# Stage x start-up: order of the input loads, placement of the latent-weight split, and the mask matmul in the first pair's scores

A Trainium2 kernel in raw Bass, reviewed for correctness before it was run.

## The reference

~~~python
import numpy as np
import jax
import jax.numpy as jnp
def _softmax(x, axis=-1):
    return jax.nn.softmax(x, axis=axis)
def _gelu(x):
    return jax.nn.gelu(x, approximate=True)
def _silu(x):
    return jax.nn.silu(x)
def _sigmoid(x):
    return jax.nn.sigmoid(x)
def _layernorm(x, axis=-1, eps=1e-05):
    m = jnp.mean(x, axis=axis, keepdims=True)
    v = jnp.var(x, axis=axis, keepdims=True)
    return (x - m) / jnp.sqrt(v + eps)
def _scatter_add(tgt, idx, src, axis=0):
    return tgt.at[idx].add(src)
def _segment_sum(src, seg, n):
    return jax.ops.segment_sum(src, seg, n)
kernel_name = 'mk_perceiver_d1_seqx_r4_199f71'
def setup_inputs(seed: int=0):
    np.random.seed(seed)
    _w = jnp.asarray
    def _rec_inputs():
        import jax
        import jax.numpy as jnp
        _rk = jax.random.key(seed)
        x = -0.000125 + 0.9999 * jax.random.normal(jax.random.fold_in(_rk, 1), (32, 64, 512), jnp.float32)
        _lenS = 64 - jax.random.randint(jax.random.fold_in(_rk, 7), (32,), 0, max(1, 64 // 4) + 1, jnp.int32)
        _lenS2 = 256 - jax.random.randint(jax.random.fold_in(_rk, 8), (32,), 0, max(1, 256 // 4) + 1, jnp.int32)
        _ctx_2048P = jax.random.normal(jax.random.fold_in(_rk, 11), (32, 16, 512), jnp.float32)
        _ctx_2048c = jax.random.dirichlet(jax.random.fold_in(_rk, 511), 0.3 * jnp.ones((16,), jnp.float32), (32, 256))
        _ctx_2048t = jnp.einsum('bsk,bkd->bsd', _ctx_2048c, _ctx_2048P)
        _ctx_2048t = _ctx_2048t * jax.lax.rsqrt(jnp.mean(jnp.square(_ctx_2048t)) + 1e-12) * 0.953939
        ctx_2048 = -0.000514642 + 1.00011 * (_ctx_2048t + 0.3 * jax.random.normal(jax.random.fold_in(_rk, 611), (32, 256, 512), jnp.float32))
        _validS = jnp.arange(64)[None, :] < _lenS[:, None]
        _validS2 = jnp.arange(256)[None, :] < _lenS2[:, None]
        _causal = jnp.tril(jnp.ones((64, 64), dtype=bool))
        mask_BxS2_bk0 = jnp.logical_not(jnp.broadcast_to(_validS2[:, :], (32, 256)))
        return (x, ctx_2048, mask_BxS2_bk0)
    x, ctx_2048, mask_BxS2_bk0 = _rec_inputs()
    def _L0_xattn_setup():
        import jax, jax.numpy as jnp
        import numpy as np
        key = jax.random.key(seed)
        k1, k2, k3 = jax.random.split(key, 3)
        B, S, D, M = (8, 512, 512, 128)
        hidden_states = jax.random.normal(k1, (B, S, D), dtype=jnp.float32)
        memory_tokens = jax.random.normal(k2, (B, M, D), dtype=jnp.float32)
        memory_mask = jax.random.randint(k3, (B, M), 0, 2).astype(jnp.bool_)
        return {'hidden_states': hidden_states, 'memory_tokens': memory_tokens, 'memory_mask': memory_mask}
    _L0_xattn_all = _L0_xattn_setup()
    _L0_xattn_in = {k: v for k, v in _L0_xattn_all.items() if k in ()}
    del _L0_xattn_all
    def _L0_attn_setup():
        import jax, jax.numpy as jnp
        import numpy as np
        import math
        B, S, HID = (1, 512, 512)
        H, QLR, KVLR = (16, 384, 128)
        NOPE, ROPE, VD = (128, 64, 128)
        QKD = NOPE + ROPE
        def rmsnorm(x, w, eps=1e-06):
            v = jnp.mean(x * x, axis=-1, keepdims=True)
            return w * (x * jax.lax.rsqrt(v + eps))
        def rope_tables(seq_len, dim):
            inv_freq = 1.0 / 10000.0 ** (jnp.arange(0, dim, 2, dtype=jnp.float32) / dim)
            t = jnp.arange(seq_len, dtype=jnp.float32)[:, None]
            freqs = t * inv_freq[None, :]
            freqs = jnp.concatenate([freqs, freqs], axis=-1)
            return (jnp.cos(freqs), jnp.sin(freqs))
        def rotate_half(x):
            x1, x2 = jnp.split(x, 2, axis=-1)
            return jnp.concatenate([-x2, x1], axis=-1)
        key = jax.random.key(seed)
        ks = jax.random.split(key, 8)
        s = 0.02
        return {'x': jax.random.normal(ks[0], (B, S, HID), jnp.float32), 'wq_a_w': jax.random.normal(ks[1], (QLR, HID), jnp.float32) * s, 'wq_a_b': jnp.zeros((QLR,), jnp.float32), 'q_norm_w': jnp.ones((QLR,), jnp.float32), 'wq_b_w': jax.random.normal(ks[2], (H * QKD, QLR), jnp.float32) * s, 'wq_b_b': jnp.zeros((H * QKD,), jnp.float32), 'wkv_a_w': jax.random.normal(ks[3], (KVLR + ROPE, HID), jnp.float32) * s, 'wkv_a_b': jnp.zeros((KVLR + ROPE,), jnp.float32), 'kv_norm_w': jnp.ones((KVLR,), jnp.float32), 'wkv_b_w': jax.random.normal(ks[4], (H * (NOPE + VD), KVLR), jnp.float32) * s, 'wo_w': jax.random.normal(ks[5], (HID, H * VD), jnp.float32) * s, 'wo_b': jnp.zeros((HID,), jnp.float32)}
    _L0_attn_all = _L0_attn_setup()
    _L0_attn_in = {k: v for k, v in _L0_attn_all.items() if k in ('wq_a_w', 'wq_a_b', 'q_norm_w', 'wq_b_w', 'wq_b_b', 'wkv_a_w', 'wkv_a_b', 'kv_norm_w', 'wkv_b_w', 'wo_w', 'wo_b')}
    del _L0_attn_all
    def _L0_ffn_setup():
        import jax, jax.numpy as jnp
        import numpy as np
        HID = 512
        INTER = 2048
        NEXP = 8
        TOPK = 2
        EPS = 1e-05
        def _mock_fused_moe(x, selected_experts, routing_weights, expert_weight):
            y = jnp.einsum('bsh,hd->bsd', x, expert_weight)
            scale = routing_weights.sum(axis=-1, keepdims=True)
            return y * scale
        key = jax.random.key(seed)
        ks = jax.random.split(key, 6)
        s = lambda fan_in: 1.0 / np.sqrt(fan_in)
        return {'hidden_states': jax.random.normal(ks[0], (4, 1024, HID), dtype=jnp.float32), 'gate_w': jax.random.uniform(ks[1], (HID, NEXP), jnp.float32, -s(HID), s(HID)), 'up_w': jax.random.uniform(ks[2], (HID, INTER), jnp.float32, -s(HID), s(HID)), 'down_w': jax.random.uniform(ks[3], (INTER, HID), jnp.float32, -s(INTER), s(INTER)), 'expert_weight': jax.random.normal(ks[4], (HID, HID), dtype=jnp.float32), 'ln_gamma': jnp.ones((HID,), jnp.float32), 'ln_beta': jnp.zeros((HID,), jnp.float32)}
    _L0_ffn_all = _L0_ffn_setup()
    _L0_ffn_in = {k: v for k, v in _L0_ffn_all.items() if k in ('gate_w', 'up_w', 'down_w', 'expert_weight', 'ln_gamma', 'ln_beta')}
    del _L0_ffn_all
    return {'x': x, 'ctx_2048': ctx_2048, 'mask_BxS2_bk0': mask_BxS2_bk0, 'L0_attn_wq_a_w': _L0_attn_in['wq_a_w'], 'L0_attn_wq_a_b': _L0_attn_in['wq_a_b'], 'L0_attn_q_norm_w': _L0_attn_in['q_norm_w'], 'L0_attn_wq_b_w': _L0_attn_in['wq_b_w'], 'L0_attn_wq_b_b': _L0_attn_in['wq_b_b'], 'L0_attn_wkv_a_w': _L0_attn_in['wkv_a_w'], 'L0_attn_wkv_a_b': _L0_attn_in['wkv_a_b'], 'L0_attn_kv_norm_w': _L0_attn_in['kv_norm_w'], 'L0_attn_wkv_b_w': _L0_attn_in['wkv_b_w'], 'L0_attn_wo_w': _L0_attn_in['wo_w'], 'L0_attn_wo_b': _L0_attn_in['wo_b'], 'L0_ffn_gate_w': _L0_ffn_in['gate_w'], 'L0_ffn_up_w': _L0_ffn_in['up_w'], 'L0_ffn_down_w': _L0_ffn_in['down_w'], 'L0_ffn_expert_weight': _L0_ffn_in['expert_weight'], 'L0_ffn_ln_gamma': _L0_ffn_in['ln_gamma'], 'L0_ffn_ln_beta': _L0_ffn_in['ln_beta']}
def reference(x, ctx_2048, mask_BxS2_bk0, L0_attn_wq_a_w, L0_attn_wq_a_b, L0_attn_q_norm_w, L0_attn_wq_b_w, L0_attn_wq_b_b, L0_attn_wkv_a_w, L0_attn_wkv_a_b, L0_attn_kv_norm_w, L0_attn_wkv_b_w, L0_attn_wo_w, L0_attn_wo_b, L0_ffn_gate_w, L0_ffn_up_w, L0_ffn_down_w, L0_ffn_expert_weight, L0_ffn_ln_gamma, L0_ffn_ln_beta):
    import jax
    import jax.numpy as jnp
    def _L0_xattn_ref(hidden_states, memory_tokens, memory_mask):
        import jax, jax.numpy as jnp
        import numpy as np
        B, S, D = hidden_states.shape
        scale = 1.0 / jnp.sqrt(jnp.asarray(D, hidden_states.dtype))
        scores = jnp.einsum('bsd,bmd->bsm', hidden_states, memory_tokens) * scale
        neg_inf = jnp.asarray(-1e+30, scores.dtype)
        scores = jnp.where(memory_mask[:, None, :], scores, neg_inf)
        attn = jax.nn.softmax(scores, axis=-1)
        readout = jnp.einsum('bsm,bmd->bsd', attn, memory_tokens)
        valid_b = jnp.any(memory_mask, axis=-1)
        out = jnp.where(valid_b[:, None, None], readout, jnp.zeros_like(readout))
        return out
    def _L0_attn_ref(x, wq_a_w, wq_a_b, q_norm_w, wq_b_w, wq_b_b, wkv_a_w, wkv_a_b, kv_norm_w, wkv_b_w, wo_w, wo_b):
        import jax, jax.numpy as jnp
        import numpy as np
        import math
        B, S, HID = (1, 512, 512)
        H, QLR, KVLR = (16, 384, 128)
        NOPE, ROPE, VD = (128, 64, 128)
        QKD = NOPE + ROPE
        def rmsnorm(x, w, eps=1e-06):
            v = jnp.mean(x * x, axis=-1, keepdims=True)
            return w * (x * jax.lax.rsqrt(v + eps))
        def rope_tables(seq_len, dim):
            inv_freq = 1.0 / 10000.0 ** (jnp.arange(0, dim, 2, dtype=jnp.float32) / dim)
            t = jnp.arange(seq_len, dtype=jnp.float32)[:, None]
            freqs = t * inv_freq[None, :]
            freqs = jnp.concatenate([freqs, freqs], axis=-1)
            return (jnp.cos(freqs), jnp.sin(freqs))
        def rotate_half(x):
            x1, x2 = jnp.split(x, 2, axis=-1)
            return jnp.concatenate([-x2, x1], axis=-1)
        bs, seq_len, _ = x.shape
        q = x @ wq_a_w.T + wq_a_b
        q = rmsnorm(q, q_norm_w)
        q = q @ wq_b_w.T + wq_b_b
        q = q.reshape(bs, seq_len, H, QKD)
        q_nope, q_pe = (q[..., :NOPE], q[..., NOPE:])
        kv_full = x @ wkv_a_w.T + wkv_a_b
        kv, k_pe = (kv_full[..., :KVLR], kv_full[..., KVLR:])
        cos, sin = rope_tables(seq_len, ROPE)
        cos4 = cos[None, :, None, :]
        sin4 = sin[None, :, None, :]
        q_pe = q_pe * cos4 + rotate_half(q_pe) * sin4
        k_pe = k_pe * cos[None] + rotate_half(k_pe) * sin[None]
        wkv_b = wkv_b_w.reshape(H, NOPE + VD, KVLR)
        q_nope = jnp.einsum('bshd,hdc->bshc', q_nope, wkv_b[:, :NOPE])
        kv = rmsnorm(kv, kv_norm_w)
        scores = (jnp.einsum('bshc,btc->bsht', q_nope, kv) + jnp.einsum('bshr,btr->bsht', q_pe, k_pe)) / math.sqrt(QKD)
        s_idx = jnp.arange(seq_len)
        mask = jnp.where(s_idx[None, :, None, None] >= s_idx[None, None, None, :], 0.0, -jnp.inf)
        scores = jax.nn.softmax(scores + mask, axis=-1)
        out = jnp.einsum('bsht,btc->bshc', scores, kv)
        out = jnp.einsum('bshc,hdc->bshd', out, wkv_b[:, NOPE:])
        out = out.reshape(bs, seq_len, H * VD)
        return out @ wo_w.T + wo_b
    def _L0_ffn_ref(hidden_states, gate_w, up_w, down_w, expert_weight, ln_gamma, ln_beta):
        import jax, jax.numpy as jnp
        import numpy as np
        HID = 512
        INTER = 2048
        NEXP = 8
        TOPK = 2
        EPS = 1e-05
        def _mock_fused_moe(x, selected_experts, routing_weights, expert_weight):
            y = jnp.einsum('bsh,hd->bsd', x, expert_weight)
            scale = routing_weights.sum(axis=-1, keepdims=True)
            return y * scale
        residuals = hidden_states
        logits = jnp.einsum('bsh,he->bse', hidden_states, gate_w)
        routing_weights, selected_experts = jax.lax.top_k(logits, TOPK)
        h = jnp.einsum('bsh,hi->bsi', residuals, up_w)
        h = jnp.square(jax.nn.relu(h))
        shared_out = jnp.einsum('bsi,ih->bsh', h, down_w)
        moe_out = _mock_fused_moe(hidden_states, selected_experts, routing_weights, expert_weight)
        y = shared_out + moe_out
        mu = y.mean(axis=-1, keepdims=True)
        var = jnp.mean(jnp.square(y - mu), axis=-1, keepdims=True)
        return (y - mu) * jax.lax.rsqrt(var + EPS) * ln_gamma + ln_beta
    x = x + _L0_xattn_ref(_layernorm(x, axis=-1), ctx_2048, mask_BxS2_bk0)
    x = x + _L0_attn_ref(_layernorm(x, axis=-1), L0_attn_wq_a_w, L0_attn_wq_a_b, L0_attn_q_norm_w, L0_attn_wq_b_w, L0_attn_wq_b_b, L0_attn_wkv_a_w, L0_attn_wkv_a_b, L0_attn_kv_norm_w, L0_attn_wkv_b_w, L0_attn_wo_w, L0_attn_wo_b)
    x = x + _L0_ffn_ref(_layernorm(x, axis=-1), L0_ffn_gate_w, L0_ffn_up_w, L0_ffn_down_w, L0_ffn_expert_weight, L0_ffn_ln_gamma, L0_ffn_ln_beta)
    return x
_drawn_inputs = setup_inputs
def setup_inputs(seed=0):
    import zlib
    import numpy as np
    out = dict(_drawn_inputs(seed))
    spreads = {'L0_attn_wq_a_b': (0.0, 2.0),
     'L0_attn_q_norm_w': (1.0, 0.6),
     'L0_attn_wq_b_b': (0.0, 2.0),
     'L0_attn_wkv_a_b': (0.0, 0.1),
     'L0_attn_kv_norm_w': (1.0, 0.6),
     'L0_attn_wo_b': (0.0, 0.1),
     'L0_ffn_ln_gamma': (1.0, 0.2),
     'L0_ffn_ln_beta': (0.0, 0.1)}
    factors = {'L0_attn_wq_a_w': 8.0, 'L0_attn_wq_b_w': 3.764, 'L0_ffn_up_w': 2.731}
    for name, (base, spread) in spreads.items():
        noise = np.random.default_rng([zlib.crc32(name.encode()), seed]).standard_normal(out[name].shape)
        drawn = base * np.exp(spread * noise) if base else spread * noise
        out[name] = jnp.asarray(drawn.astype(out[name].dtype))
    for name, factor in factors.items():
        out[name] = (out[name] * factor).astype(out[name].dtype)
    return out
~~~

## The kernel before

This version passed the check below.

Parts that the change does not touch are left out, as marked.

~~~python
from contextlib import ExitStack
import concourse.bass as bass
from concourse import mybir
F32 = mybir.dt.float32
F32R = mybir.dt.float32r
BF16 = mybir.dt.bfloat16
U8 = mybir.dt.uint8
U16 = mybir.dt.uint16
ALU = mybir.AluOpType
ACT = mybir.ActivationFunctionType
AX_X = mybir.AxisListType.X
P = 128
BATCH, SEQ, HID, CTX = 32, 64, 512, 256
TOK = BATCH * SEQ
PAIRS = TOK // P
KH = HID // P
HEADS, QLR, KVLR, NOPE, ROPE, VD = 16, 384, 128, 128, 64, 128
KQ = QLR // P
QKD = NOPE + ROPE
ZW = QLR + KVLR + ROPE
HP = HEADS // 2
VECTORS = HEADS + KQ
INTER, NEXP = 2048, 8
KI = INTER // P
BIG = 1e30
def mm3(nc, out, lhs, rhs, first=True, last=True):
    (lh, ll), (rh, rl) = lhs, rhs
    nc.tensor.matmul(out, lh, rl, start=first, stop=False)
    nc.tensor.matmul(out, ll, rh, start=False, stop=False)
    return nc.tensor.matmul(out, lh, rh, start=False, stop=last)
def bcast_rows(ap, rows=P):
    return ap.rearrange("(a d) -> a d", a=1).broadcast_to([rows, ap.shape[0]])
# ... lines 33 to 37 left out
BYTES = {F32: 4, F32R: 4, BF16: 2, U8: 1, U16: 2}
# ... lines 39 to 53 left out
WQ_COLS = HEADS * QKD
RAW_A, RAW_B = 2 * HEADS * P + KQ * WQ_COLS + 6 * HID, 10 * HID
OVER_X = 10
# ... lines 57 to 119 left out
class Banks:
    def __init__(self, nc, ctx):
        (self.turn0, self.free, self.score, self.prob, self.turn1, self.read, self.z0, self.z1) = (
            ctx.enter_context(nc.psum_tensor("b_" + n, [P, 512], F32))
            for n in "turn0 free score prob turn1 read z0 z1".split())
        self.ring = [self.turn0, self.free, self.score, self.prob]
def stage_x(nc, ctx, A, scratch, mem, banks, w):
    sb, pair = mem.rest, mem.rest.pair
    x_all = nc.alloc_sbuf_tensor_at("x_x_all", [P, PAIRS, HID], F32, offset=mem.x_tiles)
    RING = 4
    ctxT = mem.contexts("ctxT", [P, RING, KH, 2 * CTX])
    ctx_in = mem.contexts("ctx_in", [P, RING, KH, HID])
    ident = mem.ident
    w_hi = sb("w_hi", [P, KH, ZW], F32R)
    w_raw = nc.alloc_sbuf_tensor_at("x_w_raw", [P, KH, ZW], F32, offset=sb.at)
    w_lo = sb("w_lo", [P, KH, ZW], F32R)
    mask_u8 = sb("mask_u8", [BATCH, CTX], U8)
    picks = sb("picks", [P, PAIRS + CTX // P, P], U16)
    xn0 = sb("xn0", [P, HID])
    xnT0 = sb("xnT0", [P, KH, P])
    probs = sb("probs", [P, CTX])
    pT = sb("pT", [P, CTX // P, P])
    xn1 = sb("xn1", [P, HID])
    xnT1 = [pair("xnT1a", [P, KH, P]), pair("xnT1b", [P, KH, P])]
# ... lines 144 to 162 left out
    q_rstd = sb("q_rstd", [P, 2])
    b_turn0, b_turn1, b_score, b_prob, b_read = banks.turn0, banks.turn1, banks.score, banks.prob, banks.read
    b_z = [banks.z0, banks.z1]
    s = {n: ctx.enter_context(nc.semaphore("x_" + n)) for n in (
        "x_loaded0 x_loaded1 x_loaded2 x_loaded3 x_loaded4 x_loaded5 masks_loaded small_loaded w_loaded ctxT_first0 ctxT_first1 "
        "ctxT_loaded0 ctxT_loaded1 ctxT_loaded2 ctxT_loaded3 ctx_loaded0 ctx_loaded1 ctx_loaded2 ctx_loaded3 x1_first x1_rest "
        "z_stored0 z_stored1 pool_setup consts masks_built w_hi w_lo "
        "stats0 var0 eps0 rstd0 shift0 norm0 turned0 xT0 stats1 var1 eps1 rstd1 shift1 norm1 turned1 xT1_hi xT1_lo "
        "scored maxed exped inverted validated p_turned pT "
# ... lines 172 to 174 left out
    z_t = scratch["z"].rearrange("(t p) d -> t p d", p=P)
    mask_rows = picks[:, PAIRS:].bitcast(BF16).rearrange("p a n -> p (a n)")
    XR = 6
    QUERIES_AT = (11, 12, 12, 13, 13, 13)
    ZH = ZW // 2
# ... lines 180 to 188 left out
        eng.dma_start(z_t[p], zbuf[:, par]).then_inc(s[f"z_stored{par}"], 16)
    def sync(sp):
        def load_x(p):
            if p >= XR:
                sp.wait_ge(s[f"x_loaded{p % XR}"], 16 * (p // XR))
            sp.dma_start(x_all[:, p], x_t[p]).then_inc(s[f"x_loaded{p % XR}"], 16)
        def load_ctxT(p):
            if p >= RING:
                sp.wait_ge(s["scored"], p - RING + 1)
            sp.dma_start(ctxT[:, p % RING], A["ctx_turned"][p]).then_inc(s[f"ctxT_loaded{p % RING}"], 16)
        def load_ctx(p):
            if p >= RING:
                sp.wait_ge(s["read"], p - RING + 1)
            sp.dma_start(ctx_in[:, p % RING], A["ctx_rows"][p]).then_inc(s[f"ctx_loaded{p % RING}"], 16)
        def store_z(p, par):
            write_z(sp, p, par)
        def store_x1(first, n, done):
            sp.wait_ge(s["x1_done"], first + n)
            sp.dma_start(x1_t[first:first + n].rearrange("t p d -> p t d"), x_all[:, first:first + n]).then_inc(s[done], 16)
        def slot(p, par):
            if has(p + 6):
                load_x(p + 6)
            if has(p + 4):
                load_ctxT(p + 4)
            if has(p + 3):
                load_ctx(p + 3)
            if p == 2:
                w.load_vectors(sp)
            if p == 10:
                w.load_keys(sp)
            for c in range(w.QUERY_LOADS):
                if p == QUERIES_AT[c]:
                    w.load_queries(sp, c)
            if p == PAIRS - 3:
                store_x1(0, OVER_X, "x1_first")
            if p == PAIRS - 2:
                w.load_values(sp)
            if p == PAIRS - 1:
                sp.wait_ge(s["x1_first"], 16)
                w.load_last(sp)
                store_x1(OVER_X, PAIRS - 1 - OVER_X, "x1_rest")
        def first_ctxT(h):
            sp.dma_start(ctxT[:, 0, 2 * h:2 * h + 2], A["ctx_turned"][0, :, 2 * h:2 * h + 2]).then_inc(s[f"ctxT_first{h}"], 16)
        load_x(0)
        first_ctxT(0)
        load_x(1)
        first_ctxT(1)
        sp.dma_start(mask_u8[:], A["mask_BxS2_bk0"]).then_inc(s["masks_loaded"], 16)
        sp.wait_ge(s["pool_setup"], 2)
        sp.dma_start(picks[0:BATCH, 0:PAIRS].rearrange("p a n -> p (a n)"), A["picks"]).then_inc(s["masks_loaded"], 16)
        load_x(2)
        load_ctxT(1)
        load_ctx(0)
        load_x(3)
        load_ctxT(2)
        load_ctx(1)
        load_x(4)
        sp.dma_start(w_raw[:], A["w_latent"].rearrange("(k p) n -> p k n", p=P)).then_inc(s["w_loaded"], 16)
        load_ctxT(3)
        load_ctx(2)
        load_x(5)
        sp.dma_start(small[:], A["small"]).then_inc(s["small_loaded"], 16)
        slots(slot)
        return dict(store_z=store_z, store_x1=store_x1)
    def gpsimd(pool):
        g = nc.gpsimd
        held = pool.alloc_register("x_pool_held")
        g.memset(ident[:], 0.0).then_inc(s["pool_setup"], 1)
        g.memset(neg_half[:], -0.5).then_inc(s["consts"], 1)
        g.memset(mem.eps[:], 1e-5).then_inc(s["consts"], 1)
        pool.wait_ge(s["pool_setup"], 1)
        g.affine_select(out=ident[:], in_=ident[:], compare_op=ALU.not_equal, fill=1.0, base=0,
                        pattern=[[-1, P]], channel_multiplier=1).then_inc(s["consts"], 1)
        g.memset(picks[:].bitcast(F32), 0.0).then_inc(s["pool_setup"], 1)
        def rstd_of(k, p):
            pool.wait_ge(s["consts"], 3)
            pool.wait_ge(s[f"norm{k}"], p)
            pool.wait_ge(s[f"eps{k}"], p + 1)
            g.tensor_tensor(rstd[k][:], var_eps[k][:], neg_half[:, 0:1], ALU.pow).then_inc(s[f"rstd{k}"], 1)
            n = count(pool, held, p + 1)
            pool.wait_ge(s["consts"], 3)
            pool.wait_ge(s[f"rstd{k}"], n)
            g.tensor_scalar(shift[k][:], mean_var[k][:, 0:1], rstd[k][:], -1.0, ALU.mult, ALU.mult).then_inc(s[f"shift{k}"], 1)
        def latent_rstd(p):
            pool.wait_ge(s["q_scaled"], p)
            pool.wait_ge(s["z_kv"], p)
            pool.wait_ge(s["q_var"], 2 * (p + 1))
            g.tensor_tensor(q_rstd[:], q_var[:], neg_half[:], ALU.pow).then_inc(s["q_rstd"], 1)
        def rotate(p, par):
            k, h = zb[:, par, QLR + KVLR:ZW], ROPE // 2
            pool.wait_ge(s["small_loaded"], 16)
            pool.wait_ge(s["z_rope"], p)
            pool.wait_ge(s["z_biased"], 2 * (p + 1))
            g.tensor_tensor(rope_tmp[:, 0, :], k, cos, ALU.mult).then_inc(s["z_parts"], 1)
            g.tensor_tensor(rope_tmp[:, 1, 0:h], k[:, h:ROPE], sin[:, 0:h], ALU.mult).then_inc(s["z_parts"], 1)
            g.tensor_tensor(rope_tmp[:, 1, h:ROPE], k[:, 0:h], sin[:, h:ROPE], ALU.mult).then_inc(s["z_parts"], 1)
            pool.wait_ge(s[f"z_stored{par}"], 8 * (p - par))
            pool.wait_ge(s["z_parts"], 3 * (p + 1))
            g.tensor_tensor(zbuf[:, par, QLR + KVLR:ZW], rope_tmp[:, 0, :], rope_tmp[:, 1, :], ALU.add).then_inc(s["z_rope"], 1)
        def slot(p, par):
            if has(p + 2):
                rstd_of(0, p + 2)
            if has(p - 4):
                latent_rstd(p - 4)
                rotate(p - 4, par)
            if has(p - 1):
# ... lines 295 to 302 left out
    def scalar(act):
# ... lines 304 to 318 left out
        def exp(p):
            act.wait_ge(s["maxed"], p + 1)
            act.wait_ge(s["p_turned"], p)
            act.wait_ge(s["validated"], p)
            a.activation(probs[:], b_score[:, 0:CTX], ACT.Exp, bias=negmax[:], accum_out=esum[:]).then_inc(s["exped"], 1)
        def turned_probs(p):
            act.wait_ge(s["p_turned"], p + 1)
            act.wait_ge(s["read"], p)
            a.copy(pT[:].rearrange(flat), b_prob[:, 0:CTX]).then_inc(s["pT"], 1)
        def squares(p, par):
            act.wait_ge(s["z_biased"], 2 * (p + 1))
# ... lines 330 to 360 left out
    def vector(dve):
# ... lines 362 to 395 left out
            split(xnT1[par][1][:].rearrange(flat), b_turn1[:], xnT1[par][0][:].rearrange(flat), s["xT1_lo"])
        def maximum(p):
            dve.wait_ge(s["scored"], p + 1)
            dve.wait_ge(s["validated"], p)
            v.tensor_reduce(negmax[:], b_score[:, 0:CTX], AX_X, ALU.max, negate=True).then_inc(s["maxed"], 1)
        def validate(p):
            dve.wait_ge(s["exped"], p + 1)
            v.reciprocal(rinv[:], esum[:]).then_inc(s["inverted"], 1)
            dve.wait_ge(s["inverted"], p + 1)
            dve.wait_ge(s["maxed"], p + 1)
            dve.wait_ge(s["x1_done"], p)
            v.scalar_tensor_tensor(rvalid[:], negmax[:], BIG / 2, rinv[:], ALU.is_lt, ALU.mult).then_inc(s["validated"], 1)
        def residual(p):
            dve.wait_ge(s["read"], p + 1)
            dve.wait_ge(s["validated"], p + 1)
            v.scalar_tensor_tensor(x_all[:, p], b_read[:], rvalid[:], x_all[:, p], ALU.mult, ALU.add).then_inc(s["x1_done"], 1)
            dve.wait_ge(s["x_loaded0"], 16)
            dve.wait_ge(s["x1_done"], p + 1)
            var(1, p, x_all[:, p])
        def bias(p, par):
            for n in range(2):
                dve.wait_ge(s["small_loaded"], 16)
                dve.wait_ge(s["z_made"], 2 * p + n + 1)
                if not isinstance(p, int) or p >= 2:
                    dve.wait_ge(s["q_scaled"], p - 1)
                    dve.wait_ge(s["z_parts"], 3 * (p - 1))
                cols = slice(ZH * n, ZH * n + ZH)
                v.tensor_tensor(zb[:, par, cols], b_z[n][:, 0:ZH], qkv_b[:, cols], ALU.add).then_inc(s["z_biased"], 1)
        def slot(p, par):
            maximum(p)
            if has(p + 2):
                first_var(p + 2)
            if has(p - 4):
                latent_var(p - 4)
            if has(p - 1):
                residual(p - 1)
            if has(p - 2):
                turned1_lo(p - 2, par)
            validate(p)
            if has(p - 4):
                latent_kv(p - 4, par)
            if has(p - 3):
                bias(p - 3, 1 - par)
            if p == PAIRS - 3:
                w.columns(dve)
            if p == 2:
                dve.wait_ge(s["w_hi"], 1)
                split(w_lo[:].rearrange(flat), w_raw[:].rearrange(flat), w_hi[:].rearrange(flat), s["w_lo"])
        first_var(0)
        first_var(1)
        dve.wait_ge(s["masks_loaded"], 32)
        v.tensor_scalar(mask_rows[0:BATCH], mask_u8[:], BIG, -BIG, ALU.mult, ALU.add).then_inc(s["masks_built"], 1)
        slots(slot)
        return dict(turned1_lo=turned1_lo, latent_var=latent_var, residual=residual,
                    latent_kv=latent_kv, bias=bias)
    def tensor(pe):
        t = nc.tensor
        def turn(dst, src, n=KH):
            for k in range(n):
                last = t.transpose(dst[:, P * k:P * k + P], src[:, P * k:P * k + P], ident[:])
            return last
        def turn0(p):
            pe.wait_ge(s["norm0"], p + 1)
            pe.wait_ge(s["xT0"], p)
            turn(b_turn0, xn0).then_inc(s["turned0"], 1)
        def turn1(p):
            pe.wait_ge(s["norm1"], p + 1)
            pe.wait_ge(s["xT1_lo"], p)
            turn(b_turn1, xn1).then_inc(s["turned1"], 1)
        def project(p, par):
            (xnT1_hi, xnT1_lo) = xnT1[par]
            pe.wait_ge(s["xT1_lo"], p + 1)
            if isinstance(p, int) and p == 0:
                pe.wait_ge(s["w_lo"], 1)
            for n in range(2):
                pe.wait_ge(s["z_biased"], 2 * p)
                cols = slice(ZH * n, ZH * n + ZH)
                for k in range(KH):
                    mm = mm3(nc, b_z[n][:, 0:ZH], (xnT1_hi[:, k], xnT1_lo[:, k]), (w_hi[:, k, cols], w_lo[:, k, cols]),
                             k == 0, k == KH - 1)
                mm.then_inc(s["z_made"], 1)
        def score(p):
            pe.wait_ge(s["xT0"], p + 1)
            pe.wait_ge(s["exped"], p)
            if p:
                pe.wait_ge(s[f"ctxT_loaded{p % RING}"], 16 * (p // RING + (1 if p % RING else 0)))
            if p == 0:
                pe.wait_ge(s["masks_built"], 1)
            t.matmul(b_score[:, 0:CTX], picks[:, p].bitcast(BF16), mask_rows, start=True, stop=False)
            for k in range(KH):
                if p == 0 and k % 2 == 0:
                    pe.wait_ge(s[f"ctxT_first{k // 2}"], 16)
                for b in range(2):
                    rows = slice(SEQ * b, SEQ * b + SEQ)
                    mm = t.matmul(b_score[rows, 0:CTX], xnT0[:, k, rows], ctxT[:, p % RING, k, CTX * b:CTX * b + CTX],
                                  start=False, stop=k == KH - 1)
            mm.then_inc(s["scored"], 1)
        def read(p):
            pe.wait_ge(s["pT"], p + 1)
            pe.wait_ge(s[f"ctx_loaded{p % RING}"], 16 * (p // RING + 1))
            pe.wait_ge(s["x1_done"], p)
            chunks = CTX // P
            for c in range(chunks):
                for b in range(2):
                    rows = slice(SEQ * b, SEQ * b + SEQ)
                    mm = t.matmul(b_read[rows], pT[:, c, rows], ctx_in[:, p % RING, chunks * b + c],
                                  start=c == 0, stop=c == chunks - 1)
            mm.then_inc(s["read"], 1)
        def slot(p, par):
            score(p)
            if has(p - 1):
                read(p - 1)
            if has(p - 2):
                turn1(p - 2)
            if has(p + 1):
                turn0(p + 1)
            if has(p - 3):
                project(p - 3, 1 - par)
            pe.wait_ge(s["exped"], p + 1)
            pe.wait_ge(s["pT"], p)
            turn(b_prob, probs, CTX // P).then_inc(s["p_turned"], 1)
            if p == PAIRS - 3:
                w.turn_vectors(pe)
        pe.wait_ge(s["consts"], 3)
        turn0(0)
        slots(slot)
        return dict(read=read, project=project, turn1=turn1)
    def tiles_stored(eng):
        eng.wait_ge(s["x1_first"], 16)
        eng.wait_ge(s["x1_rest"], 32)
    def over(eng):
        for par in range(2):
            eng.wait_ge(s[f"z_stored{par}"], 8 * PAIRS)
    return dict(sync=sync, gpsimd=gpsimd, scalar=scalar, vector=vector, tensor=tensor,
                tiles_stored=tiles_stored, over=over, s=s)
def stage_m(nc, ctx, A, scratch, mem, banks, w, x):
    NP_COLS = HEADS * NOPE
    T2 = 2
    GROUPS = PAIRS // T2
    HU = 4
    UNITS = HEADS // HU
    PE_COLS = HU * ROPE
    if True:
        def sem_set(names):
            return {n: ctx.enter_context(nc.semaphore("m_" + n)) for n in names.split()}
# ... lines 541 to 546 left out
        z_loaded = ctx.enter_context(nc.semaphore("m_z_loaded"))
# ... lines 548 to 561 left out
        HB = T2 * HU
# ... lines 563 to 583 left out
        SCALE = float(QKD) ** -0.5
# ... lines 585 to 592 left out
        def runs(g, n, lag=0):
            if not isinstance(g, int):
                return True
            u = UNITS * g + n - lag
            return 0 <= u < UNITS * GROUPS
        def has_next(g):
            return not isinstance(g, int) or g + 1 < GROUPS
        def sync(sp):
# ... lines 601 to 619 left out
            def slot(g, n, u, z_read):
                swap(u)
                if n == 0:
# ... lines 623 to 626 left out
                    else:
                        z_read()
                if n == 2 and runs(g, n, UNITS):
                    store_x2(g - 1)
                    sp.wait_ge(s["x2_stored"], 16 * g)
# ... lines 632 to 667 left out
        def scalar(act):
# ... lines 669 to 701 left out
            def slot(g, n, u, values_hi):
# ... lines 703 to 705 left out
                if runs(g, n):
                    for h in range(HU):
                        q_part(n, u, h)
                if head and u == 0:
                    for j in range(3):
                        values_hi(HEADS - w.LATE + j)
                if runs(g, n, 1):
                    probs(u - 1)
                if head and u == 1:
                    for j in range(3, w.LATE):
                        values_hi(HEADS - w.LATE + j)
                if n == 3 and has_next(g):
                    for j in range(T2):
                        latent(g + 1, j)
# ... lines 720 to 722 left out
                if runs(g, n):
                    if n == 0:
                        values(g)
                    if n == 3 and has_next(g):
                        keys(g + 1)
            return dict(latent=latent, keys=keys, exp=exp,
                        groups=lambda values_hi: slots(act, lambda g, n, u: slot(g, n, u, values_hi)), q_part=q_part,
                        probs=probs, out=out)
        def vector(dve):
# ... lines 732 to 786 left out
            def slot(g, n, u, values_lo):
# ... lines 788 to 790 left out
                if runs(g, n):
                    rotate(n, u)
                if head and u == 0:
                    for j in range(3):
                        values_lo(HEADS - w.LATE + j)
                if runs(g, n, 1):
                    invert(u - 1)
                if runs(g, n, 1):
                    probs(u - 1)
                if head and u == 1:
                    for j in range(3, w.LATE):
                        values_lo(HEADS - w.LATE + j)
                if n == 3 and has_next(g):
                    for j in range(T2):
                        latent(g + 1, j)
                if n == 1 and runs(g, n, 2):
                    residual(g - 1)
                if runs(g, n, 1):
# ... lines 809 to 820 left out
        def tensor(pe):
# ... lines 822 to 838 left out
            def rope_half(g, n, u, m):
# ... lines 840 to 846 left out
                for k in range(KQ):
                    mm = mm3(nc, b_r[:, T2 * P * m:T2 * P * (m + 1)], (wq_hi[:, k, cols], wq_lo[:, k, cols]),
                             (zT_hi[:, k], zT_lo[:, k]), k == 0, k == KQ - 1)
                if m == HU // 2 - 1:
                    mm.then_inc(s["rope_made"], 1)
            def turn_scores(u):
                pe.wait_ge(s["masked"], 2 * (u + 1))
                turn(b_sc, lambda k: scT[:, P * k:P * k + P], HB // 2).then_inc(s["s_turned"], 1)
            def q_unit(g, n, u):
                if not (isinstance(u, int) and u < 2):
                    pe.wait_ge(s["oT_lo"], 2 * (u - 1))
                for h in range(HU):
                    cols = slice(NOPE * (HU * n + h), NOPE * (HU * n + h) + NOPE)
                    for k in range(KQ):
                        mm = mm3(nc, b_q[h // 2][:, 256 * (h % 2):256 * (h % 2) + 256], (wq_hi[:, k, cols], wq_lo[:, k, cols]),
                                 (zT_hi[:, k], zT_lo[:, k]), k == 0, k == KQ - 1)
                    if h % 2:
                        mm.then_inc(s["q_made"], 1)
            def turn_probs(u):
                pe.wait_ge(s["normed"], u + 1)
                turn(b_p, lambda k: e[:, 2 * k:2 * k + 2].rearrange("p b k -> p (b k)"), HB // 2).then_inc(s["p_turned"], 1)
            def project(g, n, u, j):
# ... lines 869 to 873 left out
                for h in range(HU):
                    w = HU * n + h
                    mm = mm3(nc, b_w[j][:], (oT_hi[:, h, tok], oT_lo[:, h, tok]), (wvo_hi[:, w], wvo_lo[:, w]),
                             w == 0, w == HEADS - 1)
                if j == T2 - 1:
                    mm.then_inc(s["oT_used"], 1)
            def weigh(g, u, next_q):
                pe.wait_ge(s["kv_lo"], g + 1)
# ... lines 882 to 884 left out
                for j in range(T2):
                    cols = slice(HU * SEQ * j, HU * SEQ * (j + 1))
                    for n, (kv, p) in enumerate(((kv_hi, pT_lo), (kv_lo, pT_hi), (kv_hi, pT_hi))):
                        for b in range(2):
                            rows = slice(SEQ * b, SEQ * b + SEQ)
                            mm = t_.matmul(b_q[b][:, cols], kv[rows, j], p[rows, cols], start=n == 0, stop=n == 2)
                mm.then_inc(s["pv"], 1)
            def scores(g, u):
                pe.wait_ge(s["q_done"], 4 * (u + 1))
# ... lines 894 to 897 left out
                for j in range(T2):
                    for h in range(2):
                        for b in range(2):
                            rows, tok = slice(SEQ * b, SEQ * b + SEQ), slice(SEQ * (2 * j + b), SEQ * (2 * j + b) + SEQ)
                            t_.matmul(out[h][rows, j], keys_all[:, 0, j, b], qT[:, h::2, tok], start=j == 0, stop=False)
                for j in range(T2):
                    for h in range(2):
                        for b in range(2):
                            rows, of = slice(SEQ * b, SEQ * b + SEQ), slice(SEQ * h, SEQ * h + SEQ)
                            tok = slice(SEQ * (2 * j + b), SEQ * (2 * j + b) + SEQ)
                            mm = t_.matmul(out[h][rows, j], keys_all[of, 1, j, b], qpe[of, :, tok], start=False,
                                            stop=j == T2 - 1)
                mm.then_inc(s["scored"], 1)
            def slot(g, n, u, fill_values):
                def before(lag):
                    return (g, n - lag) if n >= lag else (g - 1, n - lag + UNITS)
                head = isinstance(u, int)
                if runs(g, n):
                    q_unit(g, n, u)
                if head and u == 0:
                    for j in range(3):
                        if j == 2:
                            pe.wait_ge(s["k_done"], 1)
                        fill_values(HEADS - w.LATE + j)
                if head and u == 2:
                    pe.wait_ge(w.s["lo"], w.FILLS)
                if runs(g, n, 2):
                    project(*before(2), u - 2, 0)
                if runs(g, n, 1):
                    turn_probs(u - 1)
                if head and u == 1:
                    for j in range(3, w.LATE):
                        fill_values(HEADS - w.LATE + j)
                if n == 3 and has_next(g):
                    turn_latent(g + 1, 0)
                if runs(g, n, 2):
                    project(*before(2), u - 2, 1)
                if n == 3 and has_next(g):
                    turn_latent(g + 1, 1)
                if runs(g, n, 1):
                    weigh(before(1)[0], u - 1, runs(g, n))
                if runs(g, n):
                    scores(g, u)
                    if n == 3 and has_next(g):
                        turn_keys(g + 1)
                    ahead = (g, n + 1) if n < 3 else (g + 1, 0)
# ... lines 944 to 952 left out
class Weights:
    R = 4
    KEY_FILLS = HEADS // R * KQ
    FILLS = KEY_FILLS + HEADS
    ROPE_ROUNDS = 2
    QUERY_LOADS = 6
    RAW_LOADS = 1 + QUERY_LOADS
    LATE = 5
    def __init__(self, nc, ctx, A, mem, banks):
# ... lines 962 to 964 left out
        self.s = {n: ctx.enter_context(nc.semaphore("w_" + n)) for n in
# ... lines 966 to 977 left out
    KQ_FILLS = KQ
# ... lines 979 to 1001 left out
    def tensor(self, pe):
        t, s, mem = self.nc.tensor, self.s, self.mem
        def fill_keys(f):
# ... lines 1005 to 1010 left out
            for j in range(self.R):
                mm = t.matmul(self.bank(f)[:, NOPE * j:NOPE * j + NOPE],
                              mem.wq_raw[:, k, NOPE * (first + j):NOPE * (first + j) + NOPE],
                              mem.keys_raw[:, first + j], start=True, stop=True)
            mm.then_inc(s["filled"], 1)
        def fill_bias(x):
            pe.wait_ge(x["s"]["z_biased"], 2 * PAIRS)
            pe.wait_ge(s["cols"], 2)
            for j in range(HEADS):
                mm = t.matmul(self.banks.z1[:, j:j + 1], mem.keys_raw[:, j], self.b_col[:, j:j + 1], start=True, stop=True)
            mm.then_inc(s["biased"], 1)
        def fill_values(j):
            f = self.KEY_FILLS + j
            pe.wait_ge(s["last_loaded"], 48)
            late = f - (self.FILLS - self.LATE)
            pe.wait_ge(s["lo"], f - (self.R - 1) if late < 0 else f - late if late < 3 else f - 2)
            t.matmul(self.bank(f)[:], mem.values_raw[:, j], mem.out_raw[:, j], start=True, stop=True).then_inc(s["filled"], 1)
        return dict(fill_keys=fill_keys, fill_bias=fill_bias, fill_values=fill_values)
    def scalar(self, act):
# ... lines 1030 to 1070 left out
def stage_f(nc, ctx, A, scratch, out, mem, banks, m):
    T2 = 2
    GROUPS = PAIRS // T2
    HALF = HID // 2
    def sem_set(names):
        return {n: ctx.enter_context(nc.semaphore("f_" + n)) for n in names.split()}
# ... lines 1077 to 1090 left out
    UNITS = KI // 2
    UP_CHUNKS, DOWN_CHUNKS = UNITS, 4
# ... lines 1093 to 1104 left out
    EX_CHUNK = UP_CHUNKS
    CHUNKS = len(chunks)
    FLIGHT = 3
    w_loaded = [ctx.enter_context(nc.semaphore(f"f_w_loaded{n}")) for n in range(FLIGHT)]
    loaded_after = [16 * sum(len(chunks[d][3]) for d in range(c % FLIGHT, c + 1, FLIGHT)) for c in range(CHUNKS)]
    def later(eng, slot):
# ... lines 1111 to 1114 left out
        slot(GROUPS - 2, 0)
        slot(GROUPS - 1, 1, last=True)
    def sync(sp):
        def load_x2():
# ... lines 1119 to 1127 left out
        def second_x2():
            sp.dma_start(x2[1][:], x2_t[1]).then_inc(s["x2_loaded1"], 16)
        def slot(i, par, last=False):
            sp.wait_ge(s["out_done"], 2 * i)
            sp.dma_start(out_t[i - 1], x2[1 - par][:]).then_inc(s[f"out_stored{1 - par}"], 16)
# ... lines 1133 to 1142 left out
    def gpsimd(pool):
# ... lines 1144 to 1149 left out
        def scale_gamma(i):
            for j in range(T2):
                pool.wait_ge(s["norm1"], 2 * i + j + 1)
                g.tensor_tensor(y[:, j], y[:, j], gamma[:], ALU.mult).then_inc(s["scaled1"], 1)
        def slot(i, par, first=False, last=False):
            for n in range(UNITS):
                if first and n == 0:
                    pool.wait_ge(m["s"]["pv"], HEADS * PAIRS // 8)
                if first and n == UNITS // 2:
                    pool.wait_ge(m["s"]["oT_used"], HEADS * PAIRS // 8)
                pool.wait_ge(s["h_hi"], UNITS * i + n + 1)
                g.tensor_tensor(hT_lo[:, 2 * n:2 * n + 2].rearrange("p m n -> p (m n)"), h[:, n % 2],
                                hT_hi[:, 2 * n:2 * n + 2].bitcast(F32).rearrange("p m n -> p (m n)"),
                                ALU.subtract).then_inc(s["h_lo"], 1)
                if n == 0 and not first:
                    scale_gamma(i - 1)
                if n == 5 and not last:
                    rsqrt(0, i + 1)
            for j in range(T2):
# ... lines 1169 to 1174 left out
        def groups():
            slot(0, 0, first=True)
            later(pool, slot)
        return dict(rsqrt=rsqrt, groups=groups)
    def scalar(act):
# ... lines 1180 to 1193 left out
        def h_round(i, n):
            act.wait_ge(s["squared"], UNITS * i + n + 1)
            act.wait_ge(s["down"], 2 * i)
            a.copy(hT_hi[:, 2 * n:2 * n + 2].rearrange("p m n -> p (m n)"), h[:, n % 2]).then_inc(s["h_hi"], 1)
        def finish(i, last=False):
            for j in range(T2):
                act.wait_ge(s["sum2"], 2 * i + j + 1)
# ... lines 1201 to 1203 left out
            if not last:
                turned(i + 1, 0)
                turned(i + 1, 1)
        def slot(i, par, last=False):
            for n in range(UNITS):
                relu(i, n)
# ... lines 1210 to 1213 left out
    def vector(dve):
# ... lines 1215 to 1248 left out
        def finish(i, par):
            for j in range(T2):
                dve.wait_ge(s["scaled1"], 2 * i + j + 1)
                dve.wait_ge(s["x2_beta"], 2 * (i + 1))
                v.tensor_tensor(x2[par][:, j], x2[par][:, j], y[:, j], ALU.add).then_inc(s["out_done"], 1)
        def after_units(i, par, last=False):
            seen = count(dve, held, 2 * i + 2)
            dve.wait_ge(s["x2_loaded0"], 16)
# ... lines 1257 to 1274 left out
            if last:
                norm1(i)
                finish(i, par)
        def slot(i, par, last=False):
            for n in range(UNITS):
                square(i, n)
                if n == 0:
                    norm1(i - 1)
                if n == 1:
                    finish(i - 1, 1 - par)
                if n == 4 and not last:
                    first_var(i + 1, 1 - par)
                if n == UNITS - 1 and not last:
                    norm0(i + 1, 1 - par, 0)
            after_units(i, par, last)
        return dict(first_var=first_var, norm0=norm0, split_weights=split_weights, turned=turned, square=square,
                    after_units=after_units, groups=lambda: later(dve, slot))
    def tensor(pe):
        t = nc.tensor
        def turn(i, j, first=False):
            pe.wait_ge(s["norm0"], 2 * i + j + 1)
            if not first or j:
# ... lines 1297 to 1300 left out
        def up(i, n):
            if n == 0:
                pe.wait_ge(s["xT_lo"], 2 * (i + 1))
            if isinstance(i, int) and i == 0:
                pe.wait_ge(s["w_lo"], n + 1)
            if not isinstance(i, int) or i or n >= 2:
                pe.wait_ge(s["relu"], UNITS * i + n - 1)
            for m in range(2):
                cols = slice(P * (2 * n + m), P * (2 * n + m) + P)
                for k in range(KH):
                    mm = mm3(nc, b_u[n % 2][:, T2 * P * m:T2 * P * (m + 1)], (up_hi[:, k, cols], up_lo[:, k, cols]),
                             (xnT_hi[:, k], xnT_lo[:, k]), k == 0, k == KH - 1)
            mm.then_inc(s["up"], 1)
        def after_units(i, first=False, last=False):
            if first:
                pe.wait_ge(s["w_lo"], EX_CHUNK + 1)
            pe.wait_ge(s["weighted"], 4 * i)
            for j in range(T2):
# ... lines 1319 to 1322 left out
                for k in range(KH):
                    mm = mm3(nc, b_g[:, HALF * j:HALF * j + HALF], (xnT_hi[:, k, cols], xnT_lo[:, k, cols]),
                             (ex_hi[:, k, NEXP + HALF:], ex_lo[:, k, NEXP + HALF:]), k == 0, k == KH - 1)
                mm.then_inc(s["expert"], 1)
            if not last:
                turn(i + 1, 0)
# ... lines 1329 to 1331 left out
            for j in range(T2):
                cols = slice(P * j, P * j + P)
                pe.wait_ge(s["summed"], 2 * i)
                for n in range(KI):
                    if first and j == 0 and n % (KI // DOWN_CHUNKS) == 0:
                        pe.wait_ge(s["w_lo"], EX_CHUNK + 2 + n // (KI // DOWN_CHUNKS))
                    mm = mm3(nc, b_d[j][:], (hT_hi[:, n, cols], hT_lo[:, n, cols]), (down_hi[:, n], down_lo[:, n]),
                             n == 0, n == KI - 1)
                mm.then_inc(s["down"], 1)
                if j == 0 and not last:
                    turn(i + 1, 1)
        def slot(i, par, last=False):
            for n in range(UNITS):
                up(i, n)
# ... lines 1346 to 1348 left out
def program(nc, A, scratch, out):
    with ExitStack() as ctx:
        mem, banks = Memory(nc), Banks(nc, ctx)
        weights = Weights(nc, ctx, A, mem, banks)
        X = stage_x(nc, ctx, A, scratch, mem, banks, weights)
        M = stage_m(nc, ctx, A, scratch, mem, banks, weights, X)
        F = stage_f(nc, ctx, A, scratch, out, mem, banks, M)
        L = PAIRS - 1
        G, U = PAIRS // 2 - 1, HEADS * PAIRS // 8 - 1
# ... lines 1358 to 1557 left out
        def _(pe):
# ... lines 1559 to 1590 left out
            m["turn_probs"](U - 1)
            f["turn"](0, 0, True)
            m["project"](G, 1, U - 2, 1)
            f["turn"](0, 1, True)
            m["weigh"](G, U - 1, True)
            m["scores"](G, U)
            m["project"](G, 2, U - 1, 0)
# ... lines 1598 to 1601 left out
            f["up"](0, 1)
            m["weigh"](G, U, False)
            f["up"](0, 2)
            m["project"](G, 3, U, 0)
            m["project"](G, 3, U, 1)
            for n in range(3, F["UNITS"]):
                f["up"](0, n)
            f["after_units"](0, first=True)
            f["groups"]()
_INS = ["x", "mask_BxS2_bk0", "L0_attn_wo_b", "L0_ffn_gate_w", "L0_ffn_up_w", "L0_ffn_down_w", "L0_ffn_expert_weight", "L0_ffn_ln_gamma",
# ... lines 1612 to 1618 left out
def rope_tables_turned():
    import numpy as np
    cos, sin = rope_tables()
    return np.ascontiguousarray(np.concatenate([cos, cos], 1).T), np.ascontiguousarray(np.concatenate([-sin, -sin], 1).T)
def picks():
    import numpy as np
    one = 0x3F80
# ... lines 1626 to 1628 left out
def laid_out(inputs):
# ... lines 1630 to 1636 left out
    return {
        "small": np.concatenate([np.concatenate([np.concatenate(rope_tables(), 1)] * 2, 0), np.tile(rows, (P, 1))], 1),
        "vectors": np.concatenate([q_bias[:, 0:NOPE], np.asarray(inputs["L0_attn_q_norm_w"]).reshape(KQ, P),
                                   q_bias[:, NOPE:].reshape(HP, P)], 0),
        "ctx_rows": ctx.reshape(PAIRS, 2, 2, P, HID).transpose(0, 3, 1, 2, 4).reshape(PAIRS, P, KH, HID),
        "ctx_turned": ctx.reshape(PAIRS, 2, CTX, KH, P).transpose(0, 4, 3, 1, 2).reshape(PAIRS, P, KH, 2 * CTX),
        "w_latent": np.concatenate([inputs["L0_attn_wq_a_w"], inputs["L0_attn_wkv_a_w"]], 0).T,
        "attn_raw": np.concatenate([
# ... lines 1645 to 1649 left out
def kernel(**inputs):
# ... lines 1651 to 1658 left out
    A = {n: nc.dram_tensor(n + "_dram", a.shape, mybir.dt.from_np(a.dtype), kind="ExternalInput").ap()
         for n, a in arrays.items()}
    out = nc.dram_tensor("out_dram", (BATCH, SEQ, HID), F32, kind="ExternalOutput").ap()
    scratch = {n: nc.dram_tensor(n + "_scratch", shape, F32, kind="Internal").ap()
# ... lines 1663 to 1667 left out
~~~

## The change

The change shortens the start of stage x. The x tiles and turned contexts that the first pairs need are queued ahead of the large `w_latent` load, and both halves of the first turned context come before the second x tile. The low-part split of the latent weights moves one slot later to match the later load. For pair 0 the context matmuls now open the score accumulation and the mask matmul closes it, so the first scores can begin before the masks are built.

~~~diff
--- before.py
+++ after.py
@@ -230,24 +230,24 @@
         def first_ctxT(h):
             sp.dma_start(ctxT[:, 0, 2 * h:2 * h + 2], A["ctx_turned"][0, :, 2 * h:2 * h + 2]).then_inc(s[f"ctxT_first{h}"], 16)
         load_x(0)
         first_ctxT(0)
+        first_ctxT(1)
         load_x(1)
-        first_ctxT(1)
         sp.dma_start(mask_u8[:], A["mask_BxS2_bk0"]).then_inc(s["masks_loaded"], 16)
         sp.wait_ge(s["pool_setup"], 2)
         sp.dma_start(picks[0:BATCH, 0:PAIRS].rearrange("p a n -> p (a n)"), A["picks"]).then_inc(s["masks_loaded"], 16)
         load_x(2)
+        load_x(3)
         load_ctxT(1)
         load_ctx(0)
-        load_x(3)
+        load_x(4)
         load_ctxT(2)
         load_ctx(1)
-        load_x(4)
+        load_x(5)
+        load_ctxT(3)
         sp.dma_start(w_raw[:], A["w_latent"].rearrange("(k p) n -> p k n", p=P)).then_inc(s["w_loaded"], 16)
-        load_ctxT(3)
         load_ctx(2)
-        load_x(5)
         sp.dma_start(small[:], A["small"]).then_inc(s["small_loaded"], 16)
         slots(slot)
         return dict(store_z=store_z, store_x1=store_x1)
     def gpsimd(pool):
@@ -437,9 +437,9 @@
             if has(p - 3):
                 bias(p - 3, 1 - par)
             if p == PAIRS - 3:
                 w.columns(dve)
-            if p == 2:
+            if p == 3:
                 dve.wait_ge(s["w_hi"], 1)
                 split(w_lo[:].rearrange(flat), w_raw[:].rearrange(flat), w_hi[:].rearrange(flat), s["w_lo"])
         first_var(0)
         first_var(1)
@@ -478,18 +478,20 @@
             pe.wait_ge(s["xT0"], p + 1)
             pe.wait_ge(s["exped"], p)
             if p:
                 pe.wait_ge(s[f"ctxT_loaded{p % RING}"], 16 * (p // RING + (1 if p % RING else 0)))
-            if p == 0:
-                pe.wait_ge(s["masks_built"], 1)
-            t.matmul(b_score[:, 0:CTX], picks[:, p].bitcast(BF16), mask_rows, start=True, stop=False)
+            if p:
+                t.matmul(b_score[:, 0:CTX], picks[:, p].bitcast(BF16), mask_rows, start=True, stop=False)
             for k in range(KH):
                 if p == 0 and k % 2 == 0:
                     pe.wait_ge(s[f"ctxT_first{k // 2}"], 16)
                 for b in range(2):
                     rows = slice(SEQ * b, SEQ * b + SEQ)
                     mm = t.matmul(b_score[rows, 0:CTX], xnT0[:, k, rows], ctxT[:, p % RING, k, CTX * b:CTX * b + CTX],
-                                  start=False, stop=k == KH - 1)
+                                  start=p == 0 and k == 0, stop=p != 0 and k == KH - 1)
+            if p == 0:
+                pe.wait_ge(s["masks_built"], 1)
+                mm = t.matmul(b_score[:, 0:CTX], picks[:, p].bitcast(BF16), mask_rows, start=False, stop=True)
             mm.then_inc(s["scored"], 1)
         def read(p):
             pe.wait_ge(s["pT"], p + 1)
             pe.wait_ge(s[f"ctx_loaded{p % RING}"], 16 * (p // RING + 1))
~~~

## The check

The check is the build for the chip, then a run in the instruction-level simulator with its race detector on. The run must end, and the outputs must be finite and agree with the reference within bounds. The ways it can end:

A. it passes
B. a data race: two accesses to the same memory (SBUF, PSUM or DRAM) that nothing orders, a PSUM bank conflict among them
C. a semaphore race: a wait that different increments can meet, or an increment or clear that is not ordered with a wait and can change what the wait sees
D. deadlock or hang: instructions wait on each other for ever, whether the build finds the cycle, the simulator stops, or the run times out
E. NaN or inf turns up in an output or on the way
F. wrong values: finite, but they differ from the reference by more than the check allows
G. a read of memory that was never written or still holds another tile's data, or an access out of bounds
H. the build refuses the kernel: no space, an operand or instruction that the hardware rules do not allow, or a check of the builder such as low-precision accumulation
I. the chip stops the program with an error

## The review, before the run

**Latent weights, `w_lo` (least trusted).** The only visible increment of `s["w_lo"]` is the DVE `split(... s["w_lo"])`, which now runs under `if p == 3`. Its consumer is PE `project(0)`: `if isinstance(p, int) and p == 0: pe.wait_ge(s["w_lo"], 1)`. PE calls it from slot 3, through `if has(p - 3): project(p - 3, 1 - par)`.

DVE slot 3 runs in this order: `maximum(3)`, `first_var(5)`, `residual(2)`, `turned1_lo(1)`, `validate(3)`, `bias(0)`, then the split. `bias(0)` with n = 0 executes `dve.wait_ge(s["z_made"], 2 * p + n + 1)`, that is `z_made >= 1`. Only `mm.then_inc(s["z_made"], 1)` in `project` raises that semaphore, and pair 0 is the first to do so.

The cycle is therefore:
- PE in `project(0)` waits for `w_lo >= 1`, with the value at 0.
- DVE in `bias(0)` waits for `z_made >= 1`, with the value at 0.
- The split that would raise `w_lo` stands behind `bias(0)` in the same in-order DVE stream.

With the old `p == 2`, `has(-1)` was false. Slot 2 had no `bias`, and the split came a whole slot before the first one.

A possible escape is that slot 3 is not an unrolled slot. Slots with `has(p - 4)` can join a runtime loop only from p = 4, so p = 3 should be a Python int. If it were not, the Python test `p == 3` could not pick out that slot, which is no better.

Nothing earlier blocks:
- `validate(3)` needs `exped >= 4`.
- `exp(3)` needs `maxed >= 4`, `p_turned >= 3` and `validated >= 3`. All are met from slots 0–2 and `maximum(3)`.
- On PE, `score(3)`, `read(2)`, `turn1(1)` and `turn0(4)` precede `project(0)`, and DVE's work through slot 2 supplies what they need from DVE.

After that everything starves. PE never issues the probability transposes for pair 3. ACT stops on `p_turned >= 4`, GpSimd's first `rotate` on `z_biased >= 2`, and SP's `load_ctxT(8)` on `scored >= 5`.

**Scores bank, pair 0.** For k = 0 both halves carry `start=True`. Rows 0–63 and 64–127 are separate quadrant pairs, so neither start clears the other's bits (the Trainium skill, "PSUM — Partial Sum Buffer", gives the zero region as bank × written quadrants). The mask matmul then adds with `start=False` over columns 0–255 on all 128 partitions, where every bit is set. `scored` hangs on that last matmul, one increment per pair as before. Safe.

**Masks.** `masks_built` is still waited for before the first read of `picks` and `mask_rows`, and later pairs follow in PE order. DVE builds the rows after `masks_loaded >= 32`, which covers both DMAs. The DVE prologue does not depend on `score(0)`, so delaying that wait creates no cycle. Safe.

**Numerics.** Pair 0 adds the mask last instead of first. A masked score still ends at about -1e30, and an unmasked one gains 0. Safe.

**DMA order.** `load_x(0..5)`, `load_ctxT(1..3)` and `load_ctx(0..2)` carry no waits at these indices. Each goes to its own slot, and every semaphore receives the same number of increments. Consumers wait on those semaphores, not on issue order. The only SP wait in the prologue, `pool_setup >= 2`, is met by GpSimd alone. Safe.

**Overlay of `w_raw` and `w_lo`.** Both sit at the same offset, and the split works in place after `w_hi >= 1`. The later `w_raw` load keeps its own semaphore. No new race.

**Build.** Shapes, dtypes and allocation are unchanged, and only start/stop flags and order move.

Chances: A 2%, B 1%, C 1%, D 93%, E 0.5%, F 1%, G 0.5%, H 1%, I 0%.

Forecast: D

## The result

The version deadlocked.

~~~text
DeadlockException: Deadlock detected!
simulate(): machine quiescent with 6 timeline(s) still parked — deadlock:
  core 0 I-1462: parked on SemWait { wait: SyncWait { sync_type: semaphore, id: 161, ant_name: Some("x_p_turned"), wait_mode: sem_ge_imm, wait_value: Some(4), wait_reg: None }, receive_overhead_ns: 4 }
  core 0 I-205: parked on SemWait { wait: SyncWait { sync_type: semaphore, id: 156, ant_name: Some("x_scored"), wait_mode: sem_ge_imm, wait_value: Some(5), wait_reg: None }, receive_overhead_ns: 0 }
  core 0 I-2926: parked on SemWait { wait: SyncWait { sync_type: semaphore, id: 165, ant_name: Some("x_z_made"), wait_mode: sem_ge_imm, wait_value: Some(1), wait_reg: None }, receive_overhead_ns: 7 }
  core 0 I-2928: parked on DeviceAcquire { device: Engine { engine: DVE, component: WAIT_STAGE }, role: OTHER, parts: DeviceParts { mask: 65535, mode: 0 } }
  core 0 I-4811: parked on SemWait { wait: SyncWait { sync_type: semaphore, id: 138, ant_name: Some("x_w_lo"), wait_mode: sem_ge_imm, wait_value: Some(1), wait_reg: None }, receive_overhead_ns: 12 }
  core 0 I-605: parked on SemWait { wait: SyncWait { sync_type: semaphore, id: 144, ant_name: Some("x_norm0"), wait_mode: sem_ge_imm, wait_value: Some(6), wait_reg: None }, receive_overhead_ns: 8 }
  Core 0: PE waits for DVE, DVE waits for PE.
  The program has branches, so an instruction said to be still to come may never run.
  Core 0: PE is stuck at I-4811 (EventSemaphore, just before kernel.py:28): x_w_lo (Sem138) is 0 and must be >= 1. DVE I-2931 (TensorTensor, kernel.py:366) would add 1, but comes 3 instructions after I-2926, where DVE is stuck.
  Core 0: DVE is stuck at I-2926 (TensorTensor, kernel.py:423): x_z_made (Sem165) is 0 and must be >= 1. PE I-4823 (Matmult, kernel.py:30) would add 1, but comes 12 instructions after I-4811, where PE is stuck; 31 more instructions would add to it.
  Core 0: PL is stuck at I-605 (EventSemaphore, just before kernel.py:267): x_norm0 (Sem144) is 5 and must be >= 6. ACT I-1466 (Activation, kernel.py:309) would add 1, but comes 3 instructions after I-1462, where ACT is stuck; 10 more instructions would add to it.
  Core 0: ACT is stuck at I-1462 (EventSemaphore, just before kernel.py:327): x_p_turned (Sem161) is 3 and must be >= 4. PE I-4840 (Matmult, kernel.py:455) would add 1, but comes 27 instructions after I-4811, where PE is stuck; 12 more instructions would add to it.
[cut]
~~~

## The repair

A later version passed the same check. Against the failing version:

~~~diff
--- before.py
+++ after.py
@@ -428,25 +428,25 @@
             if has(p - 4):
                 latent_var(p - 4)
             if has(p - 1):
                 residual(p - 1)
             if has(p - 2):
                 turned1_lo(p - 2, par)
             validate(p)
             if has(p - 4):
                 latent_kv(p - 4, par)
+            if p == 3:
+                dve.wait_ge(s["w_hi"], 1)
+                split(w_lo[:].rearrange(flat), w_raw[:].rearrange(flat), w_hi[:].rearrange(flat), s["w_lo"])
             if has(p - 3):
                 bias(p - 3, 1 - par)
             if p == PAIRS - 3:
                 w.columns(dve)
-            if p == 3:
-                dve.wait_ge(s["w_hi"], 1)
-                split(w_lo[:].rearrange(flat), w_raw[:].rearrange(flat), w_hi[:].rearrange(flat), s["w_lo"])
         first_var(0)
         first_var(1)
         dve.wait_ge(s["masks_loaded"], 32)
         v.tensor_scalar(mask_rows[0:BATCH], mask_u8[:], BIG, -BIG, ALU.mult, ALU.add).then_inc(s["masks_built"], 1)
         slots(slot)
         return dict(turned1_lo=turned1_lo, latent_var=latent_var, residual=residual,
                     latent_kv=latent_kv, bias=bias)
     def tensor(pe):
         t = nc.tensor
~~~

## Which parts matter

Each of these was run through the same check:

- only the part of the repair at lines 437 to 437 (from `if has(p - 3):`) of the failing version: read memory that it had not written, or went out of bounds ("RuntimeError: Attempt to read data for sbuf tensor x_w_raw_100 (id: 57) accessed memory that's potentially conflicting with /   - x_w_lo_101 (line 48, ")
- only the part of the repair at lines 441 to 443 (from `if p == 3:`) of the failing version: deadlocked, as before

## Why

The fault is the move of the latent-weight split in the DVE `slot` from `if p == 2:` to `if p == 3:` without moving its place within the slot. There it stands behind `bias(p - 3, 1 - par)`, and slot 3 is the first slot in which that call happens, as `bias(0)`.

**On PE, in code order.** Slot 3 calls `project(p - 3, 1 - par)`, so `project(0)`.
- After `pe.wait_ge(s["xT1_lo"], p + 1)` it runs `pe.wait_ge(s["w_lo"], 1)`.
- Its first column half then issues KH = 4 times three matmuls, 12 in all, and the last carries `mm.then_inc(s["z_made"], 1)`.

The tool agrees: the matmul that would add to `x_z_made` "comes 12 instructions after I-4811, where PE is stuck".

**On DVE, in code order.** Slot 3 runs `validate(3)`, then `bias(0)`, then the split.
- With p = 0 and n = 0, the wait `2 * p + n + 1` in `bias` is `z_made >= 1`.
- The split, which raises `w_lo`, comes after it. The tool puts it "3 instructions after I-2926, where DVE is stuck".

PE waits for `w_lo`, which DVE raises only behind its own wait. DVE waits for `z_made`, which PE raises only behind its own wait. Both semaphores are 0, so neither engine moves.

The other engines starve behind this pair:
- ACT sits in `turned_probs(3)`, wanting `x_p_turned >= 4`. The probability transposes follow `project` in the PE slot.
- SP sits in `load_ctxT(8)`, wanting `scored >= 8 - 4 + 1 = 5`.
- GpSimd sits in `rstd_of(0, 6)`, wanting `norm0 >= 6`. ACT would add to it only past its own wait.

Before the change the split ran in slot 2, before any slot with `has(p - 3)`, so it stood ahead of every `bias`.

**The repair.** It keeps `p == 3` and puts the split ahead of `bias`. DVE then raises `w_lo` before it waits for `z_made`, so PE can get past its wait in `project(0)`. This is a cure: the arithmetic still gets `w_lo` before its first use, and the cycle no longer exists.

Both parts are needed, as the part runs show.
- With only the insertion, the split stands twice. The run ended in a read of `x_w_raw_100` that conflicts with `x_w_lo_101`. `w_raw` is allocated at `offset=sb.at` directly before `w_lo = sb("w_lo", ...)`, so the two share bytes, and the first split has overwritten what the second would read. The message as printed names no instruction; that the read is the second split's is an inference. On that inference DVE had passed `bias(0)`, so the cycle was already gone.
- With only the removal, nothing shown raises `w_lo`, and the run deadlocked as before.

The new DMA order, the mask matmul at the end of pair 0's scores and its changed start and stop flags have nothing to do with the fault. They stay in the version that passed.

Returning to `if p == 2:` with the new load order should also break the cycle, but that was not run. The evidence does not say whether it would be faster or slower than the repair.

## On a chip

The kernel would hang on a chip too: the VectorE queue is in order, so the split can never pass the wait in `bias(0)`, and PE stays at its wait on `w_lo`. This rests on the code, on the Trainium skill's page "PSUM — Partial Sum Buffer", which calls the VectorE queue strict FIFO, and on its page "Debugging Trainium Hangs", which names an unsatisfiable set of semaphore waits as a cause of kernel hangs; no chip run is shown.

## The review in hindsight

The review was right in letter and cause. The deciding step was to write out DVE slot 3 as "`validate(3)`, `bias(0)`, then the split" and to set it against PE's `project(0)`, with actual values for `w_lo` and `z_made`. It then checked that both engines really reach those two waits, which the tool bears out. Its predictions for ACT (`p_turned >= 4`) and SP (`scored >= 5`) also match.

One prediction was wrong, without effect on the forecast: "GpSimd's first `rotate` on `z_biased >= 2`". The tool shows GpSimd waiting for `x_norm0 >= 6`. In GpSimd's slot, `rstd_of(0, p + 2)` stands before `rotate(p - 4, par)`, so in slot 4 the call `rstd_of(0, 6)` and its `pool.wait_ge(s[f"norm{k}"], p)` come first. Reading that slot in order, as was done for DVE, would have shown the calls that stand before `rotate`; that `norm0` stops at 5 depends on the order of ACT's slot, which is not printed.

The remark that `w_raw` and `w_lo` share an offset was correct, and the run with only the insertion bears it out.

## What to carry to other kernels

When a one-time producer moves to a later slot of a software pipeline, list everything its engine now does before it. Check each wait on that list against what the consumer can still deliver while it waits for the producer. The slot number alone does not decide: here slot 3 worked ahead of `bias` and deadlocked behind it. When the producer works in place over shared bytes, move it and do not copy it, since the run with two splits ended in a read of `w_raw` that conflicts with `w_lo`.
